# A change to a kernel

A Trainium2 kernel in Tile for eight cores. Each change is traced through the code before it is run; then its result is given, and at the end why.

## The inputs

From the reference program:

~~~python
kernel_name = 'mk_adaln_d1_jaxref_r4_2e6611'
~~~

The reference program's inputs, by name, type and shape, before any split over the cores:

~~~text
L0_attn_x: bfloat16 [16, 512, 256]
L0_attn_qkv_w: bfloat16 [768, 256]
L0_attn_qkv_b: bfloat16 [768]
L0_attn_proj_w: bfloat16 [256, 256]
L0_attn_proj_b: bfloat16 [256]
L0_ffn_gate_kernel: bfloat16 [256, 16]
L0_ffn_gate_bias: bfloat16 [16]
L0_ffn_w_gate: bfloat16 [16, 256, 128]
L0_ffn_w_up: bfloat16 [16, 256, 128]
L0_ffn_w_down: bfloat16 [16, 128, 256]
L0_ffn_sw_gate: bfloat16 [256, 256]
L0_ffn_sw_up: bfloat16 [256, 256]
L0_ffn_sw_down: bfloat16 [256, 256]
L0_c: bfloat16 [16, 256]
L0_wmod: bfloat16 [256, 1536]
~~~

## The kernel

This version passes the check below.

~~~python
from collections import deque
import ml_dtypes
import numpy as np
import concourse.tile as tile
from concourse import bass, mybir
FP = mybir.dt.float32
BF = mybir.dt.bfloat16
AF = mybir.ActivationFunctionType
ALU = mybir.AluOpType
AX = mybir.AxisListType
C = 256
NB = 2
N = 512
H = 16
E = 16
Q = 256
EPS = 1e-5
CHUNKS = [(0, 0, 2), (0, 2, 2), (1, 0, 2), (1, 2, 2)]
REACH = 70.0
SLACK = 60.0
RATE = 2.3
WAIT = 2.5
BG = 3
def input_shard_spec():
    ax = ("core_a", "core_b", "hbm")
    return {"L0_attn_x": (ax, None, None), "L0_c": (ax, None)}
def _consts():
    p = np.arange(128)
    d = p % 16
    inv = 1.0 / (10000.0 ** ((d // 2) * 2 / 16.0))
    ang = np.arange(N)[None, :] * inv[:, None]
    cos = np.cos(ang)
    sin = np.sin(ang) * np.where(d % 2 == 0, -1.0, 1.0)[:, None]
    mask = np.stack([p % 32 < 16, p % 32 >= 16, p % 32 == 16, p % 32 == 0], 1).astype(np.float32)
    tri = np.zeros((4, 4), np.float32)
    for g in range(4):
        for j in range(4):
            tri[g, j] = 1.0 if j < g else 0.0
    tri = np.broadcast_to(tri.reshape(1, 16), (128, 16))
    tof = (p[:, None] % 16 // 8 == np.arange(2)[None, :]).astype(np.float32)
    off = (p % 8 + N).astype(np.float32)[:, None]
    z = np.zeros((128, 248))
    z[p, 120 + p // 16] = 1.0
    place = np.zeros((2, 128, 128))
    for kk in range(128):
        c, h = divmod(kk, 16)
        for o in range(2):
            place[o, kk, 16 * (h % 8) + c + 8 * o] = 1.0
    blk = p[:, None] // 16 == np.arange(8)[None, :]
    f32 = np.concatenate([mask, tri, tof, off], 1).astype(np.float32)
    bf = np.concatenate([cos, sin, np.eye(128), z, place[0], place[1], blk], 1).astype(ml_dtypes.bfloat16)
    return np.ascontiguousarray(f32), np.ascontiguousarray(bf)
class K:
    def __init__(self, tc, ins, outs):
        self.tc, self.nc, self.ins, self.outs = tc, tc.nc, ins, outs
    def load(self):
        nc, w, ins = self.nc, self.wp, self.ins
        f32c, bfc = _consts()
        cf = nc.inline_tensor(f32c, name="cf32")
        cb = nc.inline_tensor(bfc, name="cbf16")
        self.x = w.tile([128, NB, 4, C], BF, name="x")
        self.qw = self.sp.tile([128, 6, C], BF, name="qw")
        self.wm = self.sp.tile([128, 2, 1536], BF, name="wm")
        self.cb = w.tile([128, 2 * N + 640], BF, name="cbt")
        self.cf = w.tile([128, 23], FP, name="cft")
        self.c = self.sp.tile([2, C], BF, name="c")
        self.brow = self.sp.tile([10, 128], BF, name="brow")
        self.pw = self.sp.tile([128, 2, C], BF, name="pw")
        x = ins["L0_attn_x"]
        wm = ins["L0_wmod"].rearrange("(k p) n -> p k n", p=128)
        qw = ins["L0_attn_qkv_w"].rearrange("(t p) c -> p t c", p=128)
        warm = w.tile([128, 1], FP, name="warm")
        nc.vector.memset(warm[:], 0.0)
        nc.scalar.activation(warm[:], warm[:], AF.Exp)
        nc.sync.dma_start(out=self.x[:, 0], in_=x[0].rearrange("(t p) c -> p t c", p=128))
        nc.scalar.dma_start(out=self.c[:], in_=ins["L0_c"][:, :])
        nc.scalar.dma_start(out=self.cb[:, 2 * N:2 * N + 128], in_=cb[:, 2 * N:2 * N + 128])
        nc.sync.dma_start(out=self.wm[:, :, 0:512], in_=wm[:, :, 0:512])
        nc.scalar.dma_start(out=self.brow[0:6, :], in_=ins["L0_attn_qkv_b"].rearrange("(t p) -> t p", p=128))
        nc.sync.dma_start(out=self.qw[:], in_=qw)
        nc.scalar.dma_start(out=self.brow[6:8, :], in_=ins["L0_attn_proj_b"].rearrange("(t p) -> t p", p=128))
        nc.gpsimd.dma_start(out=self.cf[:], in_=cf[:, :])
        nc.gpsimd.dma_start(out=self.cb[:, 2 * N + 128:], in_=cb[:, 2 * N + 128:])
        nc.sync.dma_start(out=self.cb[:, 0:2 * N], in_=cb[:, 0:2 * N])
        nc.sync.dma_start(out=self.x[:, 1], in_=x[1].rearrange("(t p) c -> p t c", p=128))
        nc.sync.dma_start(out=self.wm[:, :, 512:1536], in_=wm[:, :, 512:1536])
        nc.sync.dma_start(out=self.pw[:], in_=ins["L0_attn_proj_w"].rearrange("(t p) c -> p t c", p=128))
        self.gk = w.tile([128, 2, E], BF, name="gk")
        nc.sync.dma_start(out=self.gk[:], in_=ins["L0_ffn_gate_kernel"].rearrange("(k p) e -> p k e", p=128))
        self.gbias = w.tile([128, E], BF, name="gbias")
        nc.sync.dma_start(out=self.gbias[:], in_=ins["L0_ffn_gate_bias"].rearrange("(o e) -> o e", o=1).to_broadcast([128, E]))
        self.wg = w.tile([128, 2, 18, 128], BF, name="wg")
        self.wu = w.tile([128, 2, 18, 128], BF, name="wu")
        self.wd = w.tile([128, 18, C], BF, name="wd")
        nc.sync.dma_start(out=self.wg[:, :, 16:18], in_=ins["L0_ffn_sw_gate"].rearrange("(k p) (s m) -> p k s m", p=128, s=2))
        nc.sync.dma_start(out=self.wu[:, :, 16:18], in_=ins["L0_ffn_sw_up"].rearrange("(k p) (s m) -> p k s m", p=128, s=2))
        nc.sync.dma_start(out=self.wd[:, 16:18], in_=ins["L0_ffn_sw_down"].rearrange("(s p) h -> p s h", p=128))
        for k in range(2):
            nc.sync.dma_start(out=self.wg[:, k, 0:16], in_=ins["L0_ffn_w_gate"][:, k * 128:(k + 1) * 128, :].rearrange("e p m -> p e m"))
            nc.sync.dma_start(out=self.wu[:, k, 0:16], in_=ins["L0_ffn_w_up"][:, k * 128:(k + 1) * 128, :].rearrange("e p m -> p e m"))
        nc.sync.dma_start(out=self.wd[:, 0:16], in_=ins["L0_ffn_w_down"].rearrange("e p h -> p e h"))
        self.cos = self.cb[:, 0:N]
        self.sin = self.cb[:, N:2 * N]
        self.ident = self.cb[:, 2 * N:2 * N + 128]
        self.par = self.cf[:, 0:2]
        self.one = self.cf[:, 2:4]
        self.tri = self.cf[:, 4:20]
        self.t_of = self.cf[:, 20:22]
        self.off = self.cf[:, 22:23]
        self.band = self.cb[:, 2 * N + 128:2 * N + 376]
        self.place = self.cb[:, 2 * N + 376:2 * N + 632].rearrange("p (o m) -> p o m", o=2)
        self.blk = self.cb[:, 2 * N + 632:2 * N + 640]
        self.half = w.tile([128, 4], FP, name="half")
        nc.vector.memset(self.half[:], -0.5)
    def psum(self, shape, dt, tag, name):
        tag = "gu" if tag == "m" else tag
        return self.pp.tile(shape, dt, name=name, tag=tag, bufs={"s": 4, "o": 1, "gu": 2, "y": 1}[tag])
    def modulation(self):
        nc, w = self.nc, self.wp
        th = self.sp.tile([2, C], FP, name="cth")
        cs = self.sp.tile([2, C], FP, name="cs")
        nc.scalar.activation(th[:], self.c[:], AF.Tanh, scale=0.5)
        nc.vector.scalar_tensor_tensor(th[:], th[:], 1.0, self.c[:], ALU.add, ALU.mult)
        nc.vector.tensor_scalar(cs[:], th[:], 0.5, None, ALU.mult)
        sp = self.sp.tile([2, 3, C], BF, name="csp")
        r = self.sp.tile([2, C], FP, name="csr")
        nc.vector.tensor_copy(sp[:, 0], cs[:])
        nc.vector.tensor_tensor(r[:], cs[:], sp[:, 0], ALU.subtract)
        nc.vector.tensor_copy(sp[:, 1], r[:])
        nc.vector.tensor_tensor(sp[:, 2], r[:], sp[:, 1], ALU.subtract)
        ps = self.psum([128, 2, 3, 2], BF, "m", "cT")
        for k in range(2):
            for s in range(3):
                nc.tensor.transpose(ps[:, k, s, :], sp[:, s, k * 128:(k + 1) * 128], self.ident[0:2, 0:2])
        cT = self.sp.tile([128, 2, 6], BF, name="cTs")
        nc.vector.tensor_copy(cT[:], ps[:].rearrange("p k s b -> p k (s b)"))
        self.mod = w.tile([128, 12, 2], FP, name="mod")
        for part, (lo, hi) in enumerate(((0, 4), (4, 12))):
            mp = self.psum([128, hi - lo, 6], FP, "m", "modp")
            for j in range(lo, hi):
                for k in range(2):
                    nc.tensor.matmul(mp[:, j - lo], lhsT=self.wm[:, k, j * 128:(j + 1) * 128], rhs=cT[:, k], start=(k == 0), stop=(k == 1))
            nc.vector.tensor_reduce(self.mod[:, lo:hi], mp[:].rearrange("p j (s b) -> p j b s", b=2), AX.X, ALU.add)
            if part == 0:
                nc.vector.tensor_scalar(self.mod[:, 2:4], self.mod[:, 2:4], 1.0, None, ALU.add)
        nc.vector.tensor_scalar(self.mod[:, 8:10], self.mod[:, 8:10], 1.0, None, ALU.add)
        self.gm = {}
        for nm, j in (("a", 4), ("b", 10)):
            sg = w.tile([128, 2, 2], FP, name="sg" + nm)
            ab = w.tile([128, 2, 2], FP, name="ab" + nm)
            g = w.tile([128, 2, 2], BF, name="g" + nm)
            m = self.mod[:, j:j + 2]
            nc.vector.tensor_scalar(sg[:], m, 0.0, 2.0, ALU.is_ge, ALU.mult)
            nc.vector.tensor_scalar(ab[:], m, -1.0, None, ALU.mult)
            nc.vector.tensor_tensor(ab[:], ab[:], m, ALU.max)
            nc.vector.tensor_scalar(ab[:], ab[:], 0.25, None, ALU.max)
            nc.vector.scalar_tensor_tensor(g[:], sg[:], -1.0, ab[:], ALU.add, ALU.mult)
            self.gm[nm] = g
    def bcast_gates(self):
        nc, w = self.nc, self.wp
        self.gbc = {}
        for nm in ("a", "b"):
            t = w.tile([128, NB, C], FP, name="gbc" + nm)
            for b in range(NB):
                ps = self.psum([128, C], FP, "m", "gbp")
                for k in range(2):
                    nc.tensor.matmul(ps[:, k * 128:(k + 1) * 128], lhsT=self.gm[nm][:, k, b:b + 1].to_broadcast([128, 128]), rhs=self.ident, start=(k == 0), stop=True, skip_group_check=True)
                nc.vector.tensor_copy(t[:, b], ps[:])
                yield
            self.gbc[nm] = t
        pwT = self.sp.tile([128, 2, C], BF, name="pwT")
        ps = self.psum([128, 2, C], BF, "m", "pwp")
        for t in range(2):
            for k in range(2):
                nc.tensor.transpose(ps[:, k, t * 128:(t + 1) * 128], self.pw[:, t, k * 128:(k + 1) * 128], self.ident)
        nc.vector.tensor_copy(pwT[:], ps[:])
        yield
        self.pwg = w.tile([128, NB, 2, C], BF, name="pwg")
        for b in range(NB):
            for k in range(2):
                nc.gpsimd.tensor_tensor(self.pwg[:, b, k], pwT[:, k], self.gbc["a"][:, b], ALU.mult)
        yield
        ps = self.psum([128, C], FP, "m", "pbp")
        for k in range(2):
            nc.tensor.matmul(ps[:], lhsT=self.bcol[:, 4 + k:5 + k].to_broadcast([128, 128]), rhs=pwT[:, k], start=(k == 0), stop=False, skip_group_check=True)
        for k in range(2):
            nc.tensor.matmul(ps[:, k * 128:(k + 1) * 128], lhsT=self.bcol[:, 6 + k:7 + k].to_broadcast([128, 128]), rhs=self.ident, start=False, stop=(k == 1), skip_group_check=True)
        self.xb = w.tile([128, NB, 4, C], FP, name="xb")
        bb = self.sp.tile([128, NB, C], FP, name="bb")
        for b in range(NB):
            nc.vector.tensor_tensor(bb[:, b], ps[:], self.gbc["a"][:, b], ALU.mult)
        yield
        for b in range(NB):
            for t in range(4):
                nc.gpsimd.tensor_tensor(self.xb[:, b, t], self.x[:, b, t], bb[:, b], ALU.add)
                yield
    def weights(self):
        nc, w = self.nc, self.wp
        bs = self.sp.tile([12, 128], BF, name="bsw")
        nc.vector.tensor_copy(bs[0:8], self.brow[0:8])
        ps = self.psum([128, 8], BF, "m", "bp")
        nc.tensor.transpose(ps[:], bs[0:8], self.ident[0:8, 0:8])
        self.bcol = w.tile([128, 8], BF, name="bcol")
        nc.vector.tensor_copy(self.bcol[:], ps[:])
        sw = self.sp.tile([4, 128], BF, name="bsw2")
        sv = sw[:].rearrange("a (i two) -> a i two", two=2)
        bv = self.brow[0:4].rearrange("a (i two) -> a i two", two=2)
        nc.vector.tensor_copy(sv[:, :, 0], bv[:, :, 1])
        nc.vector.tensor_copy(sv[:, :, 1], bv[:, :, 0])
        ps2 = self.psum([128, 4], BF, "m", "bp2")
        nc.tensor.transpose(ps2[:], sw[:], self.ident[0:4, 0:4])
        self.bq = w.tile([128, 2, 4], FP, name="bq")
        nc.vector.tensor_copy(self.bq[:, 0], ps[:, 0:4])
        nc.vector.tensor_copy(self.bq[:, 1], ps2[:])
        self.wT = self.sp.tile([128, 2, 768], BF, name="wT")
        self.wR = self.sp.tile([128, 2, 512], BF, name="wR")
        for k in range(2):
            p = self.psum([128, 768], BF, "s", "wtp")
            for t in range(6):
                nc.tensor.transpose(p[:, t * 128:(t + 1) * 128], self.qw[:, t, k * 128:(k + 1) * 128], self.ident)
            nc.vector.tensor_copy(self.wT[:, k], p[:])
            src = self.wT[:, k, 0:512].rearrange("p (i two) -> p i two", two=2)
            dst = self.wR[:, k].rearrange("p (i two) -> p i two", two=2)
            nc.scalar.copy(dst[:, :, 0], src[:, :, 1])
            nc.scalar.copy(dst[:, :, 1], src[:, :, 0])
        nc.gpsimd.tensor_scalar(self.wd[:, 16:18], self.wd[:, 16:18], 0.5, None, ALU.mult)
        self.gb5 = w.tile([128, E], FP, name="gb5")
        nc.vector.tensor_scalar(self.gb5[:], self.gbias[:], 0.5, None, ALU.add)
    def ln_tiles(self, src, n, tag):
        nc, r = self.nc, self.rp
        st = r.tile([128, n, 6], FP, name="st" + tag)
        mv = r.tile([128, n, 2], FP, name="mv" + tag)
        ve = r.tile([128, n], FP, name="ve" + tag)
        rs = r.tile([128, n], FP, name="rs" + tag)
        for i in range(n):
            nc.vector.bn_stats(st[:, i], src(i))
        for i in range(n):
            nc.vector.bn_aggr(mv[:, i], st[:, i])
        nc.vector.tensor_scalar(ve[:], mv[:, :, 1], EPS, None, ALU.add)
        nc.gpsimd.tensor_tensor(rs[:], ve[:], self.half[:, 0:n], ALU.pow)
        return mv, rs
    def ln_steps(self, src, n, tag):
        nc, r = self.nc, self.rp
        st = r.tile([128, n, 6], FP, name="st" + tag)
        mv = r.tile([128, n, 2], FP, name="mv" + tag)
        ve = r.tile([128, n], FP, name="ve" + tag)
        rs = r.tile([128, n], FP, name="rs" + tag)
        for i in range(n):
            nc.vector.bn_stats(st[:, i], src(i))
            yield
        for i in range(n):
            nc.vector.bn_aggr(mv[:, i], st[:, i])
            yield
        nc.vector.tensor_scalar(ve[:], mv[:, :, 1], EPS, None, ALU.add)
        nc.gpsimd.tensor_tensor(rs[:], ve[:], self.half[:, 0:n], ALU.pow)
        return mv, rs
    def norm1(self, b):
        nc, r = self.nc, self.rp
        mv, rs = self.ln_tiles(lambda i: self.x[:, b, i], 4, "1")
        xh = r.tile([128, 4, C], BF, name="xh")
        for i in range(4):
            nc.vector.tensor_scalar(xh[:, i], self.x[:, b, i], mv[:, i, 0:1], rs[:, i:i + 1], ALU.subtract, ALU.mult)
        return xh
    def qkv(self, b, xh, ramp):
        nc, r = self.nc, self.rp
        big = "s" if ramp else "gu"
        hT = r.tile([128, 2, N], BF, name="hT")
        for k in range(2):
            ps = self.psum([128, N], BF, big, "htp")
            for i in range(4):
                nc.tensor.transpose(ps[:, i * 128:(i + 1) * 128], xh[:, i, k * 128:(k + 1) * 128], self.ident)
            if ramp:
                nc.scalar.activation(hT[:, k], ps[:], AF.Identity, scale=self.mod[:, 2 + k, b:b + 1], bias=self.mod[:, k, b:b + 1])
            else:
                nc.vector.tensor_scalar(hT[:, k], ps[:], self.mod[:, 2 + k, b:b + 1], self.mod[:, k, b:b + 1], ALU.mult, ALU.add)
        yield
        kp, qp, kk = self.kp[b], self.qp[b], self.kk
        va = self.va[b]
        nc.gpsimd.memset(va[:, :, :, 16:17], 1.0)
        qc, sqq = {}, {}
        def rope(t, dst, comp, sq, is_k):
            pa = self.psum([128, N], FP, big, "qa")
            pb = self.psum([128, N], FP, big, "qb")
            for k in range(2):
                nc.tensor.matmul(pa[:], lhsT=self.wT[:, k, t * 128:(t + 1) * 128], rhs=hT[:, k], start=(k == 0), stop=(k == 1))
            for k in range(2):
                nc.tensor.matmul(pb[:], lhsT=self.wR[:, k, t * 128:(t + 1) * 128], rhs=hT[:, k], start=(k == 0), stop=(k == 1))
            t1 = r.tile([128, N], FP, name="t1")
            t2 = r.tile([128, N], FP, name="t2")
            nc.vector.scalar_tensor_tensor(t1[:], pa[:], self.bq[:, 0, t:t + 1], self.cos, ALU.add, ALU.mult)
            nc.vector.scalar_tensor_tensor(t2[:], pb[:], self.bq[:, 1, t:t + 1], self.sin, ALU.add, ALU.mult)
            yield
            nc.gpsimd.tensor_tensor(comp, t1[:], t2[:], ALU.add)
            if ramp:
                nc.scalar.activation(sq, comp, AF.Square)
            else:
                yield
                nc.gpsimd.tensor_tensor(sq, comp, comp, ALU.mult)
            for par in range(2):
                if not is_k:
                    nc.vector.tensor_scalar(dst[:, par, t % 2], comp, self.par[:, par:par + 1], None, ALU.mult)
                elif ramp:
                    nc.scalar.activation(dst[:, par, t % 2], comp, AF.Identity, scale=self.par[:, par:par + 1], bias=self.one[:, par:par + 1])
                else:
                    nc.vector.tensor_scalar(dst[:, par, t % 2], comp, self.par[:, par:par + 1], self.one[:, par:par + 1], ALU.mult, ALU.add)
            yield
        def values():
            for i2 in range(2):
                p = self.psum([128, 2, C], FP, big, "vp")
                for i in range(2):
                    for k in range(2):
                        nc.tensor.matmul(p[:, i], lhsT=hT[:, k, (i2 * 2 + i) * 128:(i2 * 2 + i + 1) * 128], rhs=self.wT[:, k, 512:768], start=(k == 0 and i == 0), stop=(k == 1), skip_group_check=True)
                src = p[:].rearrange("p i (h d) -> p i h d", d=16)
                if ramp:
                    nc.scalar.copy(va[:, i2 * 2:i2 * 2 + 2, :, 0:16], src)
                else:
                    nc.vector.tensor_copy(va[:, i2 * 2:i2 * 2 + 2, :, 0:16], src)
                yield
        self.values = values
        def chain(ts):
            for t in ts:
                yield from rope(2 + t, kp, kk[:, 1 + 2 * t], kk[:, 4 * t], True)
            if ramp:
                for t in ts:
                    qc[t] = r.tile([128, N], BF, name="qc")
                    sqq[t] = r.tile([128, N], BF, name="sqq")
                    yield from rope(t, qp, qc[t][:], sqq[t][:], False)
            if not ramp:
                for _ in range(5):
                    yield
            nk = self.psum([128, 64], FP, "m", "nk")
            for t in ts:
                sq8 = kk[:, 4 * t].rearrange("p (n c) -> p c n", c=8)
                for c in range(8):
                    z = 120 - 16 * c - 8 * t
                    nc.tensor.matmul(nk[:], lhsT=self.band[:, z:z + 128], rhs=sq8[:, c], start=(t == ts[0] and c == 0), stop=(t == ts[-1] and c == 7))
            top = r.tile([128, 8], FP, name="top")
            ix = r.tile([128, 8], mybir.dt.uint16, name="ix")
            nc.vector.max(top[:], nk[:])
            nc.vector.max_index(ix[:], top[:], nk[:])
            tb = r.tile([128, 1], BF, name="tb")
            nc.vector.tensor_copy(tb[:], top[:, 4:5])
            ixt = r.tile([128, 2, 4], BF, name="ixt")
            nc.vector.tensor_tensor(ixt[:], ix[:, 0:4].unsqueeze(1).to_broadcast([128, 2, 4]), self.t_of.unsqueeze(2).to_broadcast([128, 2, 4]), ALU.mult)
            yield
            yield
            ip = self.psum([128, 2, 2], FP, "m", "ip")
            ixv = ixt[:].rearrange("p t (c o) -> p t c o", o=2)
            for o in range(2):
                nc.tensor.matmul(ip[:], lhsT=self.place[:, o], rhs=ixv[:, :, :, o], start=(o == 0), stop=(o == 1))
            iu = r.tile([128, 2, 4], mybir.dt.uint16, name="iu")
            nc.vector.tensor_scalar(iu[:].rearrange("p t (a c) -> p t a c", a=2), ip[:].unsqueeze(2).to_broadcast([128, 2, 2, 2]), 8.0, self.off, ALU.mult, ALU.add)
            kr = self.psum([128, 128], FP, "m", "kr")
            nc.tensor.matmul(kr[:], lhsT=tb[:].to_broadcast([128, 128]), rhs=self.ident, start=True, stop=True)
            kn = r.tile([128, H], FP, name="kn")
            nc.vector.tensor_reduce(kn[:], kr[:].rearrange("p (c h) -> p h c", c=8), AX.X, ALU.max)
            kt = {}
            for t in ts:
                kt[t] = r.tile([128, 36], BF, name=f"kt{t}")
                nc.gpsimd.indirect_copy(kt[t][:], kk[:, 2 * t:2 * t + 3].rearrange("p a n -> p (a n)"), iu[:, t, 0:3], i_know_this_is_slow=True)
            yield
            if not ramp:
                for t in ts:
                    qc[t] = r.tile([128, N], BF, name="qc")
                    sqq[t] = r.tile([128, N], BF, name="sqq")
                    yield from rope(t, qp, qc[t][:], sqq[t][:], False)
            yield "gathered"
            kb = {}
            for t in ts:
                kb[t] = r.tile([128, 8, 32], BF, name="kb")
                nc.vector.tensor_tensor(kb[t][:], kt[t][:, 0:32].unsqueeze(1).to_broadcast([128, 8, 32]), self.blk.unsqueeze(2).to_broadcast([128, 8, 32]), ALU.mult)
            yield
            yield
            nt_ = len(ts)
            mc = r.tile([128, 4, 8 * nt_], BF, name="mc", padded_shape=[128, 4, H])
            for u, t in enumerate(ts):
                for i2 in range(2):
                    p = self.psum([128, 2, 256], FP, big, "tp")
                    for i in range(2):
                        q0 = (2 * i2 + i) * 128
                        nc.tensor.matmul(p[:, i], lhsT=qc[t][:, q0:q0 + 128], rhs=kb[t][:].rearrange("p h i -> p (h i)"), start=(i == 0), stop=True, skip_group_check=True)
                    nc.vector.tensor_reduce(mc[:, 2 * i2:2 * i2 + 2, 8 * u:8 * u + 8], p[:].rearrange("p q (h i) -> p q h i", i=32), AX.X, ALU.max, negate=True)
                    yield
            nq = self.psum([128, 4, 8 * nt_], FP, "m", "nq")
            for i in range(4):
                for u, t in enumerate(ts):
                    nc.tensor.matmul(nq[:, i, 8 * u:8 * u + 8], lhsT=sqq[t][:, i * 128:(i + 1) * 128], rhs=self.blk, start=(i == 0 and u == 0), stop=True, skip_group_check=True)
            shp = [128, 4, 8 * nt_]
            d1 = r.tile(shp, FP, name="d1", padded_shape=[128, 4, H])
            d2 = r.tile(shp, FP, name="d2", padded_shape=[128, 4, H])
            fl = r.tile([128, 1], FP, name="fl")
            flb = r.tile([128, 1], BF, name="flb")
            nc.vector.tensor_scalar(d1[:], mc[:], -1.0, (REACH + SLACK) * 4.0, ALU.mult, ALU.add)
            nc.vector.scalar_tensor_tensor(d1[:], d1[:], 0.0, d1[:], ALU.max, ALU.mult)
            nc.vector.tensor_tensor(d2[:], nq[:], kn[:, 8 * ts[0]:8 * ts[-1] + 8].unsqueeze(1).to_broadcast(shp), ALU.mult)
            nc.vector.tensor_tensor(d2[:], d2[:], d1[:], ALU.is_gt)
            nc.vector.tensor_reduce(fl[:], d2[:], AX.XY, ALU.max)
            nc.vector.tensor_copy(flb[:], fl[:])
            yield
            yield
            fp = self.psum([1, 1], FP, "m", "fp")
            nc.tensor.matmul(fp[:], lhsT=flb[:], rhs=self.onec[:], start=True, stop=True)
            fi = r.tile([1, 1], mybir.dt.int32, name="fi")
            nc.vector.tensor_copy(fi[:], fp[:])
            yield
            yield "flag"
            yield
            yield
            ET = mybir.EngineType
            unsafe = nc.values_load(fi[0:1, 0:1], engines=(ET.PE, ET.DVE), min_val=0, max_val=128)
            with self.tc.If(unsafe > 0, preferred_fallthrough_block=False):
                for i in range(4):
                    for u, t in enumerate(ts):
                        for h in range(8):
                            j, par = h // 2, h % 2
                            p = self.psum([128, N], FP, big, "mx")
                            nc.tensor.matmul(p[:], lhsT=qp[32 * j:32 * j + 32, par, t, i * 128:(i + 1) * 128], rhs=kp[32 * j:32 * j + 32, par, t], start=True, stop=True)
                            nc.vector.tensor_reduce(mc[:, i, 8 * u + h:8 * u + h + 1], p[:], AX.X, ALU.max, negate=True)
                nc.vector.tensor_scalar(mc[:], mc[:], SLACK * 4.0, None, ALU.add)
            mp = self.psum([8 * nt_, 4, 128], BF, "m", "mp")
            for i in range(4):
                nc.tensor.transpose(mp[:, i], mc[:, i], self.ident)
            mT = r.tile([8 * nt_, N], BF, name="mT", bufs=1, padded_shape=[16, N])
            nc.vector.tensor_scalar(mT[:], mp[:].rearrange("a i n -> a (i n)"), SLACK * -4.0, None, ALU.add)
            for u, t in enumerate(ts):
                for par in range(2):
                    nc.sync.dma_start(out=qp[(16 if par == 0 else 0)::32, par, t], in_=mT[8 * u + par:8 * u + 8:2])
            yield
        self.chain = chain
    def attn_ticks(self, ci):
        nc, r = self.nc, self.mp
        b, t0, nt = CHUNKS[ci]
        qn, q0 = nt * 128, t0 * 128
        kp, qp = self.kp[b], self.qp[b]
        kn = 4 // nt
        for t in range(2):
            for par in range(2):
                hs = [8 * t + 2 * j + par for j in range(4)]
                pts = [r.tile([128, 4, qn], BF, name="P", bufs=8, padded_shape=[128, 4, Q]) for _ in hs]
                for k0 in range(0, 4, kn):
                    ss = [self.psum([128, kn, qn], FP, "s", "S") for _ in hs]
                    for i in range(kn):
                        kt = k0 + i
                        for j in range(4):
                            nc.tensor.matmul(ss[j][:, i], lhsT=kp[32 * j:32 * j + 32, par, t, kt * 128:(kt + 1) * 128], rhs=qp[32 * j:32 * j + 32, par, t, q0:q0 + qn], start=(i == 0), stop=True, skip_group_check=True)
                    def ex(j, k0=k0, ss=ss):
                        nc.scalar.activation(pts[j][:, k0:k0 + kn], ss[j][:], AF.Exp, scale=0.25)
                    if k0 + kn == 4:
                        for j, h in enumerate(hs):
                            self.pvq.append((ci, h, pts[j], par == 1 and j == 3))
                    yield ex
    def pv(self):
        nc, r = self.nc, self.mp
        ci, h, pt, last = self.pvq.popleft()
        b, t0, nt = CHUNKS[ci]
        qn, k = nt * 128, h // 8
        va = self.va[b]
        if h % 8 == 0:
            self.O = self.om[:, 0:nt * 136].rearrange("p (i h d) -> p i h d", i=nt, h=8)
        O = self.O
        for i in range(nt):
            for kt in range(4):
                nc.tensor.matmul(O[:, i, h % 8], lhsT=pt[:, kt, i * 128:(i + 1) * 128], rhs=va[:, kt, h], start=(kt == 0), stop=(kt == 3), skip_group_check=True)
        if last:
            if k == 0:
                self.aT[ci] = self.cp.tile([128, 2, qn], BF, name="aT", padded_shape=[128, 2, Q])
            iv = r.tile([128, nt, 8], FP, name="iv")
            nc.vector.reciprocal(iv[:], O[:, :, :, 16])
            at = r.tile([128, nt, 8, 16], BF, name="at", padded_shape=[128, 2, 8, 16])
            nc.vector.tensor_tensor(at[:], O[:, :, :, 0:16], iv[:].unsqueeze(3).to_broadcast([128, nt, 8, 16]), ALU.mult)
            self.norm_at = self.slot
            self.aux.append(self.turn(ci, k, at))
    def turn(self, ci, k, at):
        nc = self.nc
        nt = CHUNKS[ci][2]
        for _ in range(3):
            yield
        tp = self.om[:, 272:272 + nt * 64].bitcast(BF)
        for i in range(nt):
            nc.tensor.transpose(tp[:, i * 128:(i + 1) * 128], at[:, i].rearrange("p h d -> p (h d)"), self.ident)
        nc.vector.tensor_copy(self.aT[ci][:, k], tp)
        if k == 1:
            self.aux.append(self.head(ci))
        yield
    def head(self, ci):
        nc, r = self.nc, self.mp
        b, t0, nt = CHUNKS[ci]
        qn = nt * 128
        while self.done < ci - 1:
            yield
        aT = self.aT[ci]
        x2 = self.cp.tile([128, nt, C], FP, name="x2")
        yield
        yield
        pp = self.psum([128, nt, C], FP, "m", "prj")
        for i in range(nt):
            for k in range(2):
                nc.tensor.matmul(pp[:, i], lhsT=aT[:, k, i * 128:(i + 1) * 128], rhs=self.pwg[:, b, k], start=(i == 0 and k == 0), stop=(k == 1), skip_group_check=True)
        nc.vector.tensor_tensor(x2[:], pp[:], self.xb[:, b, t0:t0 + nt], ALU.add)
        yield
        mv, rs = yield from self.ln_steps(lambda i: x2[:, i], nt, "2")
        yield
        yield
        yield
        xh = r.tile([128, nt, C], BF, name="xh2")
        for i in range(nt):
            nc.vector.tensor_scalar(xh[:, i], x2[:, i], mv[:, i, 0:1], rs[:, i:i + 1], ALU.subtract, ALU.mult)
            yield
        yield
        yield
        yield
        hT = self.cp.tile([128, 2, qn], BF, name="h2T")
        tp = self.psum([128, 2, qn], BF, "m", "h2p")
        for k in range(2):
            for i in range(nt):
                nc.tensor.transpose(tp[:, k, i * 128:(i + 1) * 128], xh[:, i, k * 128:(k + 1) * 128], self.ident)
        for k in range(2):
            nc.scalar.activation(hT[:, k], tp[:, k], AF.Identity, scale=self.mod[:, 8 + k, b:b + 1], bias=self.mod[:, 6 + k, b:b + 1])
        yield
        yield
        yield
        lg = self.om[:, 400:400 + nt * E].rearrange("p (i e) -> p i e", i=nt)
        for i in range(nt):
            for k in range(2):
                nc.tensor.matmul(lg[:, i], lhsT=hT[:, k, i * 128:(i + 1) * 128], rhs=self.gk[:, k], start=(i == 0 and k == 0), stop=(k == 1), skip_group_check=True)
        th = r.tile([128, nt, E], FP, name="th")
        nc.scalar.activation(th[:], lg, AF.Tanh, scale=0.5)
        self.hd[ci] = [x2, hT, None]
        ne = 2 // nt
        self.units.extend((ci, e) for e in [16] + ([17] if ne == 1 else []) + list(range(0, 16, ne)))
        yield
        sc = r.tile([128, nt, E], FP, name="sc")
        nc.vector.scalar_tensor_tensor(sc[:], th[:], 0.5, self.gb5[:].unsqueeze(1).to_broadcast([128, nt, E]), ALU.mult, ALU.add)
        yield
        s4 = sc[:].rearrange("p t (a c) -> p (t a) c", c=2)
        psum_ = r.tile([128, 8 * nt], FP, name="psm")
        pmax = r.tile([128, 8 * nt], FP, name="pmx")
        gs = r.tile([128, 4 * nt], FP, name="gs")
        g2 = r.tile([128, 4 * nt], FP, name="g2")
        nc.vector.tensor_tensor(psum_[:], s4[:, :, 0], s4[:, :, 1], ALU.add)
        yield
        nc.vector.tensor_tensor(pmax[:], s4[:, :, 0], s4[:, :, 1], ALU.max)
        yield
        pv = psum_[:].rearrange("p (g c) -> p g c", c=2)
        mvv = pmax[:].rearrange("p (g c) -> p g c", c=2)
        nc.vector.tensor_tensor(gs[:], pv[:, :, 0], pv[:, :, 1], ALU.max)
        yield
        nc.vector.tensor_tensor(g2[:], mvv[:, :, 0], mvv[:, :, 1], ALU.add)
        yield
        nc.vector.tensor_tensor(gs[:], gs[:], g2[:], ALU.max)
        yield
        yield
        gt = r.tile([128, nt, 4, 4], FP, name="gt")
        eq = r.tile([128, nt, 4, 4], FP, name="eq")
        rk = r.tile([128, nt, 4], FP, name="rk")
        g3 = gs[:].rearrange("p (t g) -> p t g", t=nt)
        gj = g3.unsqueeze(2).to_broadcast([128, nt, 4, 4])
        gg = g3.unsqueeze(3).to_broadcast([128, nt, 4, 4])
        nc.vector.tensor_tensor(gt[:], gj, gg, ALU.is_gt)
        yield
        nc.vector.tensor_tensor(eq[:], gj, gg, ALU.is_equal)
        yield
        nc.vector.tensor_tensor(eq[:].rearrange("p t g j -> p t (g j)"), eq[:].rearrange("p t g j -> p t (g j)"), self.tri.unsqueeze(1).to_broadcast([128, nt, 16]), ALU.mult)
        yield
        nc.vector.tensor_tensor(gt[:], gt[:], eq[:], ALU.add)
        yield
        nc.vector.tensor_reduce(rk[:], gt[:], AX.X, ALU.add)
        yield
        yield
        ms = r.tile([128, nt, E], FP, name="ms")
        nc.vector.scalar_tensor_tensor(ms[:].rearrange("p t (g c) -> p (t g) c", c=4), rk[:].rearrange("p t g -> p (t g)").unsqueeze(2).to_broadcast([128, 4 * nt, 4]), 1.5, sc[:].rearrange("p t (g c) -> p (t g) c", c=4), ALU.is_lt, ALU.mult)
        yield
        yield
        m8 = r.tile([128, nt, 8], FP, name="m8")
        mr = self.mr[:, 0:nt]
        rm = r.tile([128, nt, E], FP, name="rm")
        for i in range(nt):
            nc.vector.max(m8[:, i], ms[:, i])
            yield
        nc.vector.tensor_copy(mr[:, :, 0:4], m8[:, :, 0:4])
        yield
        for i in range(nt):
            nc.vector.match_replace(rm[:, i], mr[:, i], ms[:, i], 0.0)
            yield
        yield
        wt = r.tile([128, nt, E], FP, name="wt")
        ws = r.tile([128, nt], FP, name="ws")
        nc.vector.tensor_tensor(wt[:], ms[:], rm[:], ALU.subtract)
        yield
        nc.vector.tensor_reduce(ws[:], m8[:, :, 0:4], AX.X, ALU.add)
        yield
        nc.vector.tensor_scalar(ws[:], ws[:], 1e-20, 0.8, ALU.add, ALU.mult)
        yield
        nc.vector.reciprocal(ws[:], ws[:])
        yield
        wb = r.tile([128, nt, E], BF, name="wb")
        for i in range(nt):
            nc.vector.tensor_scalar(wb[:, i], wt[:, i], ws[:, i:i + 1], None, ALU.mult)
            yield
        yield
        yield
        yield
        yield
        wbc = self.cp.tile([128, E, qn], BF, name="wbc", padded_shape=[128, E, qn])
        wp = self.om[0:16, 272:272 + nt * 64].bitcast(BF).rearrange("a (i n) -> a i n", i=nt)
        for i in range(nt):
            nc.tensor.transpose(wp[:, i], wb[:, i], self.ident)
        wT = r.tile([16, qn], BF, name="wTb")
        nc.vector.tensor_copy(wT[:], wp.rearrange("a i n -> a (i n)"))
        yield
        wd = self.dp.tile([16, qn], BF, name="wdr")
        nc.sync.dma_start(out=wd[:], in_=wT[:])
        nc.sync.dma_start(out=wbc[:], in_=wd[:].unsqueeze(0).to_broadcast([128, E, qn]))
        self.hd[ci][2] = wbc
        self.ready[ci] = self.now + WAIT
        yield
    def unit(self):
        nc, r = self.nc, self.mp
        if self.units and len(self.pend) < 11:
            ci, e = self.units.popleft()
            b, t0, nt = CHUNKS[ci]
            qn, ne = nt * 128, 2 // nt
            hT = self.hd[ci][1]
            gu = self.psum([128, 2, ne, qn], FP, "gu", "gu")
            for j, wsrc in enumerate((self.wg, self.wu)):
                for v in range(ne):
                    for k in range(2):
                        nc.tensor.matmul(gu[:, j, v], lhsT=wsrc[:, k, e + v], rhs=hT[:, k], start=(j == 0 and v == 0 and k == 0), stop=(k == 1), skip_group_check=True)
            t = r.tile([128, ne, qn], BF, name="tg", bufs=3)
            nc.scalar.activation(t[:], gu[:, 0], AF.Tanh, scale=0.5)
            a = r.tile([128, ne, qn], BF, name="ag", bufs=3)
            nc.vector.scalar_tensor_tensor(a[:], t[:], 1.0, gu[:, 0], ALU.add, ALU.mult)
            self.step()
            self.step()
            c1 = r.tile([128, ne, qn], BF, name="c1", bufs=12)
            nc.vector.tensor_tensor(c1[:], a[:], gu[:, 1], ALU.mult)
            self.step()
            self.step()
            self.pend.append((ci, e, c1))
        if self.pend and (self.pend[0][1] >= 16 or self.ready.get(self.pend[0][0], 1e9) <= self.now):
            ci, e, c1 = self.pend.popleft()
            nt = CHUNKS[ci][2]
            ne = 2 // nt
            if e < 16:
                c2 = r.tile([128, ne, nt * 128], BF, name="c2", bufs=5)
                nc.gpsimd.tensor_tensor(c2[:], c1[:], self.hd[ci][2][:, e:e + ne], ALU.mult)
            else:
                c2 = c1
            self.dq.append((ci, e, c2))
        if self.dq and (len(self.dq) > 3 or not self.pend):
            self.down()
    def down(self):
        nc, r = self.nc, self.mp
        ci, e, cc = self.dq.popleft()
        b, t0, nt = CHUNKS[ci]
        ne = 2 // nt
        if e == 16:
            self.y = self.psum([128, nt, C], FP, "y", "y")
        y = self.y
        for v in range(ne):
            for i in range(nt):
                nc.tensor.matmul(y[:, i], lhsT=cc[:, v, i * 128:(i + 1) * 128], rhs=self.wd[:, e + v], start=(e == 16 and v == 0 and i == 0), stop=(e + v == 15), skip_group_check=True)
        if e + ne == 16:
            yg = r.tile([128, nt, C], FP, name="yg", bufs=1)
            nc.vector.tensor_tensor(yg[:], y[:], self.gbc["b"][:, b].unsqueeze(1).to_broadcast([128, nt, C]), ALU.mult)
            mine = self.cp.tile([128, nt, C], BF, name="mine", bufs=3, padded_shape=[128, 2, C])
            nc.vector.tensor_tensor(mine[:], yg[:], self.hd[ci][0][:], ALU.add)
            self.done += 1
            self.aux.append(self.emit(ci, mine))
    def emit(self, ci, mine):
        nc = self.nc
        b, t0, nt = CHUNKS[ci]
        for _ in range(4):
            yield
        cc, every = self.cc, self.every[ci]
        inc = cc.remote_dma_broadcast_einops(every[:], mine[:].rearrange("p i c -> p (i c)"), remote_sem=cc.sems[ci], repeat="R p f -> S R p f")
        cc.wait_inc(cc.sems[ci], inc, acquire=[every[:]])
        for _ in range(40):
            yield
        ov = self.outs[0].rearrange("(r b) (t p) c -> p r b t c", b=2, p=128)
        for i in range(nt):
            nc.sync.dma_start(out=ov[:, :, b, t0 + i].rearrange("p r c -> r p c"), in_=every[:, :, i * C:(i + 1) * C])
        yield
    def step(self):
        while self.aux:
            if next(self.aux[0], "end") == "end":
                self.aux.popleft()
                continue
            if len(self.aux) > 1:
                self.aux.rotate(-1)
            return
    def second(self):
        yield from self.first_chain
        yield from self.bcast_gates()
        yield from self.qkv(1, self.xh1, False)
        yield from self.chain([0, 1])
        yield from self.values()
    def main(self):
        bg = self.second()
        acc = 0.0
        for ci, (b, _, nt) in enumerate(CHUNKS):
            if b == 1:
                drain(bg)
            per = 2 if nt == 2 else 4
            for n_tick, ex in enumerate(self.attn_ticks(ci)):
                if ci == 0 and n_tick >= (4 if nt == 2 else 2):
                    drain(self.first_chain)
                self.now += 1
                ex(0)
                ex(1)
                acc += RATE
                n = int(acc)
                acc -= n
                n += len(self.units) > 16
                lead = 0 if self.units else 4
                if n and self.units:
                    self.unit()
                self.steps(lead)
                self.pvs(per // 2)
                next(bg, None)
                next(bg, None)
                ex(2)
                self.steps(2 + lead)
                ex(3)
                if n > 1 and self.units:
                    for _ in range(n - 1):
                        self.unit()
                self.pvs(per // 2)
                self.steps(2 + lead)
                for _ in range(BG):
                    next(bg, None)
        while self.pvq or self.aux or self.units or self.pend or self.dq:
            self.now += 0.4
            self.pvs(2)
            self.step()
            self.step()
            self.step()
            self.unit()
    def steps(self, n):
        for _ in range(n):
            self.step()
    def pvs(self, n):
        self.slot += 1
        n += len(self.pvq) > 5
        for _ in range(n):
            if self.pvq:
                if self.pvq[0][1] % 8 == 0 and self.slot - self.norm_at < 2:
                    return
                self.pv()
    def run(self):
        tc = self.tc
        ET = mybir.EngineType
        with (
            tc.tile_pool(name="wp", bufs=1) as self.wp,
            tc.tile_pool(name="sp", bufs=1) as self.sp,
            tc.tile_pool(name="pp", bufs=1, space=bass.MemoryType.PSUM) as self.pp,
            tc.tile_pool(name="dp", bufs=2, space=bass.MemoryType.DRAM) as self.dp,
            tc.tile_pool(name="rp", bufs=2) as self.rp,
            tc.tile_pool(name="cp", bufs=2) as self.cp,
            tc.tile_pool(name="mp", bufs=2) as self.mp,
        ):
            nc = self.nc
            self.aT, self.hd, self.ready, self.now = {}, {}, {}, 0.0
            self.load()
            self.onec = self.wp.tile([128, 1], BF, name="onec")
            nc.vector.memset(self.onec[:], 1.0)
            self.mr = self.wp.tile([128, 2, 8], FP, name="mr")
            nc.gpsimd.memset(self.mr[:], -3.0e38)
            self.kk = self.sp.tile([128, 5, N], BF, name="kk")
            nc.gpsimd.memset(self.kk[:, 2], 0.0)
            self.qp = [self.wp.tile([128, 2, 2, N], BF, name=f"qp{b}") for b in range(NB)]
            self.kp = [self.wp.tile([128, 2, 2, N], BF, name=f"kp{b}") for b in range(NB)]
            self.va = [self.wp.tile([128, 4, H, 17], BF, name=f"va{b}") for b in range(NB)]
            self.om = self.pp.tile([128, 512], FP, name="om", tag="o", bufs=1)
            xh = [self.norm1(0)]
            self.modulation()
            self.weights()
            self.pvq, self.aux, self.units, self.pend, self.dq = deque(), deque(), deque(), deque(), deque()
            self.slot, self.norm_at, self.done = 0, -9, 0
            drain(self.qkv(0, xh[0], True))
            ch0, self.first_chain = self.chain([0]), self.chain([1])
            to(ch0, "flag")
            to(self.first_chain, "gathered")
            self.xh1 = self.norm1(1)
            drain(self.values())
            drain(ch0)
            self.every = [self.dp.tile([8, 128, nt * C], BF, name=f"every{i}", bufs=1) for i, (_, _, nt) in enumerate(CHUNKS)]
            with tc.collective(replica_groups=[list(range(8))], shared_outs=[e[:] for e in self.every], sems=len(CHUNKS)) as self.cc:
                with tc.manual_schedule(engines={ET.PE, ET.Activation, ET.DVE, ET.Pool, ET.SP}):
                    self.main()
def to(g, mark):
    for x in g:
        if x == mark:
            return
def drain(g):
    for _ in g:
        pass
def kernel(tc, ins, outs):
    K(tc, ins, outs).run()
~~~

## The check

Each version is built for the chip and then run in the instruction-level simulator with its race detector on. The run must end, and the outputs must be finite and agree with the reference within bounds. A version can fail by a data race, a semaphore race, a deadlock, NaN or inf, wrong values, a read of memory that it has not written, or a refusal by the build. The simulator fills memory that was never written with NaN and refuses most reads of bytes that still belong to an earlier tile. Tile gives a tile its slot at its first write; tiles of one tag take their slots in the order in which the code first writes them, while other ready work may be reordered; a deadlock over slots is found when the kernel is built.

## Change 1, to the kernel above

~~~diff
--- before.py
+++ after.py
@@ -15,11 +15,11 @@
 E = 16
 Q = 256
 EPS = 1e-5
-CHUNKS = [(0, 0, 2), (0, 2, 2), (1, 0, 2), (1, 2, 2)]
+CHUNKS = [(0, 0, 1), (0, 1, 2), (0, 3, 1), (1, 0, 2), (1, 2, 1), (1, 3, 1)]
 REACH = 70.0
 SLACK = 60.0
 RATE = 2.3
-WAIT = 2.5
+WAIT = 3.0
 BG = 3
 def input_shard_spec():
     ax = ("core_a", "core_b", "hbm")
@@ -473,8 +473,7 @@
     def turn(self, ci, k, at):
         nc = self.nc
         nt = CHUNKS[ci][2]
-        for _ in range(3):
-            yield
+        yield from self.lag(1.0)
         tp = self.om[:, 272:272 + nt * 64].bitcast(BF)
         for i in range(nt):
             nc.tensor.transpose(tp[:, i * 128:(i + 1) * 128], at[:, i].rearrange("p h d -> p (h d)"), self.ident)
@@ -490,8 +489,7 @@
             yield
         aT = self.aT[ci]
         x2 = self.cp.tile([128, nt, C], FP, name="x2")
-        yield
-        yield
+        yield from self.lag(0.75)
         pp = self.psum([128, nt, C], FP, "m", "prj")
         for i in range(nt):
             for k in range(2):
@@ -507,8 +505,7 @@
             nc.vector.tensor_scalar(xh[:, i], x2[:, i], mv[:, i, 0:1], rs[:, i:i + 1], ALU.subtract, ALU.mult)
             yield
         yield
-        yield
-        yield
+        yield from self.lag(0.75)
         hT = self.cp.tile([128, 2, qn], BF, name="h2T")
         tp = self.psum([128, 2, qn], BF, "m", "h2p")
         for k in range(2):
@@ -517,8 +514,7 @@
         for k in range(2):
             nc.scalar.activation(hT[:, k], tp[:, k], AF.Identity, scale=self.mod[:, 8 + k, b:b + 1], bias=self.mod[:, 6 + k, b:b + 1])
         yield
-        yield
-        yield
+        yield from self.lag(0.75)
         lg = self.om[:, 400:400 + nt * E].rearrange("p (i e) -> p i e", i=nt)
         for i in range(nt):
             for k in range(2):
@@ -598,9 +594,7 @@
             nc.vector.tensor_scalar(wb[:, i], wt[:, i], ws[:, i:i + 1], None, ALU.mult)
             yield
         yield
-        yield
-        yield
-        yield
+        yield from self.lag(0.75)
         wbc = self.cp.tile([128, E, qn], BF, name="wbc", padded_shape=[128, E, qn])
         wp = self.om[0:16, 272:272 + nt * 64].bitcast(BF).rearrange("a (i n) -> a i n", i=nt)
         for i in range(nt):
@@ -670,16 +664,15 @@
     def emit(self, ci, mine):
         nc = self.nc
         b, t0, nt = CHUNKS[ci]
-        for _ in range(4):
-            yield
-        cc, every = self.cc, self.every[ci]
-        inc = cc.remote_dma_broadcast_einops(every[:], mine[:].rearrange("p i c -> p (i c)"), remote_sem=cc.sems[ci], repeat="R p f -> S R p f")
+        yield from self.lag(0.75)
+        cc, every, last = self.cc, self.every[ci], ci == len(CHUNKS) - 1
+        inc = cc.remote_dma_broadcast_einops(every[:], mine[:].rearrange("p i c -> p (i c)"), remote_sem=cc.sems[ci], repeat="R p f -> S p R f" if last else "R p f -> S R p f")
         cc.wait_inc(cc.sems[ci], inc, acquire=[every[:]])
-        for _ in range(40):
-            yield
+        yield from self.lag(4.0)
         ov = self.outs[0].rearrange("(r b) (t p) c -> p r b t c", b=2, p=128)
         for i in range(nt):
-            nc.sync.dma_start(out=ov[:, :, b, t0 + i].rearrange("p r c -> r p c"), in_=every[:, :, i * C:(i + 1) * C])
+            dst = ov[:, :, b, t0 + i]
+            nc.sync.dma_start(out=dst if last else dst.rearrange("p r c -> r p c"), in_=every[:, :, i * C:(i + 1) * C])
         yield
     def step(self):
         while self.aux:
@@ -705,13 +698,13 @@
             for n_tick, ex in enumerate(self.attn_ticks(ci)):
                 if ci == 0 and n_tick >= (4 if nt == 2 else 2):
                     drain(self.first_chain)
-                self.now += 1
                 ex(0)
                 ex(1)
                 acc += RATE
                 n = int(acc)
                 acc -= n
                 n += len(self.units) > 16
+                self.now += 0.25
                 lead = 0 if self.units else 4
                 if n and self.units:
                     self.unit()
@@ -719,13 +712,18 @@
                 self.pvs(per // 2)
                 next(bg, None)
                 next(bg, None)
+                self.now += 0.25
                 ex(2)
                 self.steps(2 + lead)
                 ex(3)
                 if n > 1 and self.units:
                     for _ in range(n - 1):
+                        self.now += 0.25
                         self.unit()
+                else:
+                    self.now += 0.25
                 self.pvs(per // 2)
+                self.now += 0.25
                 self.steps(2 + lead)
                 for _ in range(BG):
                     next(bg, None)
@@ -739,6 +737,10 @@
     def steps(self, n):
         for _ in range(n):
             self.step()
+    def lag(self, d):
+        t = self.now + d
+        while self.now < t:
+            yield
     def pvs(self, n):
         self.slot += 1
         n += len(self.pvq) > 5
@@ -784,7 +786,8 @@
             self.xh1 = self.norm1(1)
             drain(self.values())
             drain(ch0)
-            self.every = [self.dp.tile([8, 128, nt * C], BF, name=f"every{i}", bufs=1) for i, (_, _, nt) in enumerate(CHUNKS)]
+            self.every = [self.dp.tile([8, 128, nt * C], BF, name=f"every{i}", bufs=1) for i, (_, _, nt) in enumerate(CHUNKS[:-1])]
+            self.every.append(self.cp.tile([128, 8, CHUNKS[-1][2] * C], BF, name="every_s", bufs=1))
             with tc.collective(replica_groups=[list(range(8))], shared_outs=[e[:] for e in self.every], sems=len(CHUNKS)) as self.cc:
                 with tc.manual_schedule(engines={ET.PE, ET.Activation, ET.DVE, ET.Pool, ET.SP}):
                     self.main()
~~~

### Trace

1. The diff in order:
- `CHUNKS` goes from four chunks of two tiles to six of 1, 2, 1, 2, 1, 1 tiles. It reaches the tags P, S, gu, y, aT, x2, h2T, wbc, mine, the regions of `om` and `cc.sems`. `WAIT` goes from 2.5 to 3.0.
- `turn`, `head` and `emit` replace counted yields by `lag(d)`, measured on `self.now`.
- `emit`: the last chunk broadcasts as `S p R f`, and its output store is not permuted.
- `main`: `self.now` rises in quarters within a tick.
- `lag` is new.
- `run`: the last `every` is an SBUF tile `[128, 8, 256]` in `cp`, with one slot.

2. Shapes for nt=1. S is `[128, 4, 128]`, 512 fp32, one bank. gu is `[128, 2, 2, 128]`, one bank. In `om`, O takes columns 0-135, `tp` 272-335 and `lg` 400-415, all disjoint. Units are `[16]` and 0, 2, ..., 14 with ne=2, so `e == 16` covers 16 and 17; `start` falls on v=0, and `stop` on `e + v == 15`. `e + ne == 16` holds at e=14. These indices close.

3. Does `start` in `om` harm an open group? The Trainium skill's PSUM page says that `first_mm` clears the bits of the whole bank. Each O group of four `kt` matmuls is issued back to back, and `lg` starts only at `i == 0 and k == 0`; a bit cleared after a group has finished loses no data. Closed.

4. Can the eight P slots run out? A tick's four new tiles need at most four left unread. For chunk 0 the queue at tick ends is 0, 0, 2, 1. The chunk of two then ends with 3 left. The next nt=1 chunk goes: 3+4, pops 3 with the last head, the second `pvs` is blocked, 4 left; 8, pops 3 and 2, 3 left; 7, pops 3, blocked, 4 left; 8, pops 5, 3 left. Chunk 3 peaks at 4 left; chunks 4 and 5 repeat chunk 2. Never above four, so P closes. The last head of the first half of an nt=1 chunk is popped in its third tick.

5. The final store. `every_s` is `[128, 8, 256]`, partition first; `dst` is `p r c`, and the slice is the same shape. `wait_inc(..., acquire=[every[:]])` precedes the store. The remote writer is the collective, and `shared_outs` includes this tile. Its size is 8*256*2 = 4096 bytes per partition. How the builder takes an SBUF shared output is not in the printed lines; nothing there refuses it.

6. The tiles with two slots in `cp`. x2, h2T and wbc are gated by `while self.done < ci - 1`: chunk ci starts only after ci-2 is finished, so their releasing reads are already issued. `mine` has three slots. But aT is written by `turn(ci, 0)`, and `turn` has no gate. Can `aT[ci]` be written before `head(ci-2)` has issued its `prj` matmuls, the only readers of `aT[ci-2]`? With the old four chunks the latest case was aT[3], needing `head(1)`, whose gate `done < 0` never holds. The new aT[4] and aT[5] need `head(2)` and `head(3)`, gated by done >= 1 and done >= 2.

7. When does done reach 1? Count ticks globally: chunks begin at 0, 4, 12, 16, 24, 28 and end at 32. Chunk 1's last head is popped at tick 12. `turn` lags 1.0, then `head(1)` lags three times 0.75 around the layer norm, so its units appear near tick 16. The routing has about 29 yields and a further 0.75. Steps run near 13 a tick, shared by rotation with `turn(2)` and the waiting `head(2)`, so it ends near tick 20-21. `WAIT` adds 3, giving ready[1] near 23.
Chunk 0's last entry (e=14) goes down only when `len(self.dq) > 3`. Behind it stand chunk 1's 16 and 17, and the next, e=0, needs ready[1]. So done becomes 1 near tick 23. `head(2)` issues `prj` near 24-25.

8. aT[4]: `turn(4, 0)` is appended in tick 26 and lags 1.0, so it is written near 27, after `head(2)`'s `prj`. This one closes by roughly two ticks.

9. aT[5]: chunk 5's first half is popped in tick 30; the copy `nc.vector.tensor_copy(self.aT[ci][:, k], tp)` comes near tick 31-32. The live tiles are aT[3] and aT[4]. Releasing aT[3] needs `head(3)`, hence done == 2, hence chunk 1 fully down.
After ready[1], 16 routed entries of chunk 1 must leave `pend`, one per `unit()` call, then 2:16, 2:0 and 2:2 to push the last through `dq`: about 19 calls at 2.3 a tick, over 8 ticks, so past tick 31. During main ticks `unit()` runs only `if n and self.units`. The five remaining units of chunk 1 run out near 25-26, and chunk 2's nine come only after `head(2)`'s three lags, near 27, so a gap is added. Entries 2:0 and 2:2 also need ready[2]: `head(2)`'s routing to about 31, plus 3, near 34. `head(3)` then lags a further 0.75 before `prj`.

10. Could the order be rescued? Step sharing may delay `turn(5, 0)` by a tick or so, and `now` gains 0.25 on ticks with n=3, which shortens every lag alike. An optimistic count puts done == 2 near 31, the realistic count near 34. Then aT[5]'s first write stands on the vector queue ahead of everything that leads to `head(3)`. The remaining chunk 1 work needs later vector operations (`c1` products, `yg`, `mine`) and tensor work depending on them. `manual_schedule` lists the vector engine, so those cannot pass the blocked copy. The slot waits for a read that stands behind the write: a cycle.

11. Forecast. The `om` layout, P slots, unit loops and gated `cp` tiles close. The ungated aT tag with two slots and six chunks is the fault met first, by a slot wait found at the build. The doubt lies in the estimated tick times and in the SBUF shared output. The expected outcome is a deadlock.

Verdict before the run: it deadlocks (chance of passing: 30 in 100).

### Result

The version deadlocked.

~~~text
concourse.bass_interp.DeadlockException: Deadlock detected!
Tile aT_3109 (needed by I-3233, InstTensorCopy from kernel.py::480) is waiting for a slot of tag 'aT' (without tag= or offset=, a tile's tag is its name) of pool 'cp' (bufs=2); all of that tag's slots are held by aT_2461, aT_2815.
If the tiles on a line above must be live at the same time, raise bufs= for their tag or give some of them another tag.
Core 0, ins I-3235, InstTensorTensor from kernel.py::630 deadlocked waiting for instruction I-3233, InstTensorCopy from kernel.py::480 to start in instruction I-3235
Core 0, ins I-3240, InstMatmult from kernel.py::463 deadlocked waiting for instruction I-3233, InstTensorCopy from kernel.py::480 to complete in instruction I-3240
Core 0, ins I-3241, InstMatmult from kernel.py::463 deadlocked waiting for instruction I-3233, InstTensorCopy from kernel.py::480 to complete in instruction I-3241
Core 0, ins I-3241, InstMatmult from kernel.py::463 deadlocked waiting for instruction I-3240, InstMatmult from kernel.py::463 to start in instruction I-3241
Core 0, ins I-3242, InstMatmult from kernel.py::463 deadlocked waiting for instruction I-3241, InstMatmult from kernel.py::463 to start in instruction I-3242
Core 0, ins I-3244, InstMatmult from kernel.py::463 deadlocked waiting for instruction I-3
~~~

## Trying a fix

Step 9 names it: aT_3109, I-3233 (line 480), is the ungated `turn` copy; aT_2461 and aT_2815 hold both slots, and I-3235 is `c1` behind it. Four `aT` slots make reuse independent of ticks. `c1` may have the same slip: ten in `pend`, two in `dq`, one new exceed 12.

~~~diff
--- before.py
+++ after.py
@@ -464,5 +464,5 @@
         if last:
             if k == 0:
-                self.aT[ci] = self.cp.tile([128, 2, qn], BF, name="aT", padded_shape=[128, 2, Q])
+                self.aT[ci] = self.cp.tile([128, 2, qn], BF, name="aT", bufs=4, padded_shape=[128, 2, Q])
             iv = r.tile([128, nt, 8], FP, name="iv")
             nc.vector.reciprocal(iv[:], O[:, :, :, 16])
@@ -627,5 +627,5 @@
             self.step()
             self.step()
-            c1 = r.tile([128, ne, qn], BF, name="c1", bufs=12)
+            c1 = r.tile([128, ne, qn], BF, name="c1", bufs=13)
             nc.vector.tensor_tensor(c1[:], a[:], gu[:, 1], ALU.mult)
             self.step()
~~~

With four slots `aT[4]` and `aT[5]` reuse those of chunks 0 and 1, whose heads have no waiting gate. Thirteen `c1` slots cover the cap on `pend` plus entries 16 and 17. The patch adds 2560 bytes per partition; a rough total stays under 200 KiB of the usable 208. The issue order is unchanged. The main doubts are the untested SBUF shared output and a later fault in the tail, hidden so far, but they weigh less than the closed cycle. Chance of passing: 72 in 100.

The patched version produced NaN or inf.

~~~text
concourse.bass_interp.WorkerFailure: Worker process crashed during simulation: 1 (exit code 1)
Worker 1 raised bass_rust.NonfiniteError: dt.float32@S_742_set:[[512, 128], [1, 512]]_acted has 1 nonfinite elements, 0.00152587890625%
~~~

### A second try, on top of the first

The slot fault is gone; the simulation now reaches a fault it hid. Worker 1 gets one nonfinite element from an activation on `S_742`, likely an S tile of chunk 0, t=1, where `AF.Exp` overflows. With nt=1, `attn_ticks` issues the t=1 score matmuls when it resumes for `n_tick` 2, before the loop body reaches `drain(self.first_chain)`. Two ticks have made 2 * (2 + BG) = 10 calls of `next(bg, None)`. After "gathered" the chain needs 2 + 2 + 2 + 4 = 10 yields, and only call 11 runs the `If` and the `mT` copies into `qp`. So these scores lack the negative maximum. The old four ticks made 20 calls. The `CHUNKS` line set this off. The drain must precede the first t=1 matmul in the code, yet follow `ex(3)`, since the `If` needs tag `s`.

~~~diff
--- before.py
+++ after.py
@@ -697,6 +697,4 @@
             per = 2 if nt == 2 else 4
             for n_tick, ex in enumerate(self.attn_ticks(ci)):
-                if ci == 0 and n_tick >= (4 if nt == 2 else 2):
-                    drain(self.first_chain)
                 ex(0)
                 ex(1)
@@ -728,4 +726,6 @@
                 for _ in range(BG):
                     next(bg, None)
+                if ci == 0 and n_tick == (3 if nt == 2 else 1):
+                    drain(self.first_chain)
         while self.pvq or self.aux or self.units or self.pend or self.dq:
             self.now += 0.4
~~~

The chain's `qp` copies now precede the first t=1 matmul in the code, so Tile orders that read after them. At the drain all four exponentials of the tick are issued, so the `mx` tiles wait on nothing behind them. Background work moves one call earlier, which only brings `xb` and `pwg` sooner. The remaining risks are the later chunks and the SBUF shared output, whose values have not yet been compared; they keep the forecast short of certainty. Chance of passing: 77 in 100.

The patched version passed the check.

The pass confirms both causes in the simulator's check; the patched version was not run on a chip. It cures both faults and keeps the change, for 2560 more bytes per partition. The need for 13 is unproven. A gate in `turn` alone could move the wait to `at`, which has two slots and is written in `pv` without a gate. "independent of ticks" in the first try is too strong: `head(0)` and `head(1)` still count a lag before `prj`, but both are issued long before `aT[4]` and `aT[5]`. "Background work moves one call earlier" is false against the version being patched: there the drain in tick 2 had already used up the chain before the first background call of that tick. "yet follow `ex(3)`" is too strong: in the original kernel, call 11 runs the `If` between `ex(1)` and `ex(2)` of tick 2.

## Why change 1 failed

The message and the stated slot rule decide the first fault: a tile takes its slot at its first write. With four chunks, `aT[2]` and `aT[3]` waited on `head(0)` and `head(1)`, whose gates never hold.

The second rule comes from Python: a generator's code runs when the loop resumes it, before the loop body, and a read issued ahead of a write in code is not ordered after it. Twenty background calls had protected it.

On a chip. The build stops while the instructions are being ordered, so no program exists and nothing reaches a chip.

The trace in hindsight. Steps 6, 9 and 10 decided it: an ungated `aT` write against gated readers, on an in-order vector queue.

Step 7 is false at "goes down only when `len(self.dq) > 3`": the line adds `or not self.pend`. Step 9's need of 2:16, 2:0 and 2:2 behind chunk 1's last entry, and so of ready[2], inherits this; an empty `pend` can send that entry down sooner. The last sentence of step 4 is false for chunk 0, whose first half is popped by the end of its second tick; the trace uses it for chunks 4 and 5.

Recounted and right: 29 routing yields, 16 routed units, chunk starts 0, 4, 12, 16, 24, 28, the P queue, 4096 bytes.

The tick estimates for `done` in steps 7 to 10 were guesses, and step 8's closing of `aT[4]` rests on them; the message does not confirm which chunk was blocked. The SBUF shared output that step 5 left open is kept in the patched version, which passes: the builder takes it. The trace also missed the `first_chain` order, which the run of the first try then showed as a nonfinite value.

To carry over. When a change adds chunks to a pipeline, compare, for each tag, the gate on a tile's first write with the gate on the last read of the tile whose slot it takes. If only the read is gated and the gate needs work behind the write, the slots run out. When it also shortens a chunk, recount the background calls made before each generator resume that reads their result.
